# A change to a kernel

A Trainium2 kernel in raw Bass. Each change is traced through the code before it is run; then its result is given, and at the end why.

## The inputs

The reference program's inputs, by name, type and shape:

~~~text
x: float32 [32, 128, 512]
cond_1024: float32 [32, 512]
L0_cond_ln_g: float32 [512]
L0_cond_ln_b: float32 [512]
L0_cond_Wg: float32 [512, 512]
L0_cond_bg: float32 [512]
L0_cond_Wb: float32 [512, 512]
L0_cond_bb: float32 [512]
L0_cond_Wqkv: float32 [1536, 512]
L0_cond_bqkv: float32 [1536]
L0_cond_Wp: float32 [512, 512]
L0_cond_bp: float32 [512]
L0_cond_W1: float32 [2048, 512]
L0_cond_b1: float32 [2048]
L0_cond_W2: float32 [512, 2048]
L0_cond_b2: float32 [512]
L1_cond_norm1_w: float32 [512]
L1_cond_film1_w: float32 [512, 1024]
L1_cond_film1_b: float32 [1024]
L1_cond_q_w: float32 [512, 512]
L1_cond_q_b: float32 [512]
L1_cond_k_w: float32 [512, 512]
L1_cond_k_b: float32 [512]
L1_cond_v_w: float32 [512, 512]
L1_cond_v_b: float32 [512]
L1_cond_proj_w: float32 [512, 512]
L1_cond_proj_b: float32 [512]
L1_cond_norm2_w: float32 [512]
L1_cond_film2_w: float32 [512, 1024]
L1_cond_film2_b: float32 [1024]
L1_cond_mlp_w1: float32 [512, 2048]
L1_cond_mlp_b1: float32 [2048]
L1_cond_mlp_w2: float32 [2048, 512]
L1_cond_mlp_b2: float32 [512]
~~~

## The kernel

This version passes the check below. Parts that the changes do not touch are left out, as marked.

~~~python
import concourse.bass as bass
from concourse import mybir
from contextlib import ExitStack
F32 = mybir.dt.float32
F32R = mybir.dt.float32r
BF16 = mybir.dt.bfloat16
ALU = mybir.AluOpType
ACT = mybir.ActivationFunctionType
AX = mybir.AxisListType
P = 128
D = 512
C = D // P
NB = 32
GB = 4
GT = GB * P
NG = NB // GB
# ... lines 17 to 23 left out
EPS_LN, EPS_RMS = 1e-5, 1e-6
# ... lines 25 to 30 left out
def wait(engine, sem, value):
    if isinstance(value, int) and value <= 0:
        return
    engine.wait_ge(sem, value)
# ... lines 35 to 38 left out
def bank_uses(g, pos):
    return 8 * g + 2 + pos // 2
# ... lines 41 to 45 left out
def block_pair_kernel(nc, xt, cond_t, cols_d, bp0_d, bv0_d, pb1_d, b2_d, wg_t, wb_t, wqkv, wp0,
                      film1, film2, wq1, wk1, wv1_t, wp1, w1, w2, out):
    with ExitStack() as ctx:
        base = 16512
        kib = 1024
        def at(name, shape, dt, offset):
            return nc.alloc_sbuf_tensor_at(name, shape, dt, offset=base + offset)
        class Run:
            def __init__(self, offset):
                self.offset = offset
            def __call__(self, name, shape, dt=F32):
                n = 1
                for s in shape[1:]:
                    n *= s
                t = at(name, shape, dt, self.offset)
                self.offset += -(-n * (2 if dt == BF16 else 4) // 32) * 32
                return t
        keep = Run(0)
        ident = keep("ident", [P, P])
        cols = keep("cols", [P, N_COLS])
        cond = keep("cond", [P, C, NB])
        st_at = keep.offset
# ... lines 68 to 74 stand in the diff
        neg_half = keep("neg_half", [P, GB])
        stats = keep("stats", [P, 6])
        mv1 = keep("mv1", [P, 2, 2])
        ve1 = keep("ve1", [P, 2])
# ... lines 79 to 82 left out
        rstd2 = keep("rstd2", [P, GB])
        neg_max = keep("neg_max", [P, 2, HM])
        sums = keep("sums", [P, 2, HEADS])
# ... lines 86 to 92 stand in the diff
        cb1 = keep("cb1", [P, D])
        b2 = keep("b2", [P, D])
        R0 = -(-keep.offset // 64) * 64
        run = Run(R0)
# ... lines 97 to 117 left out
        stage_at = run.offset
# ... lines 119 to 128 left out
        run = Run(R0 + 64 * kib)
        wqk_hi = run("wqk_hi", [P, 2, C, D], F32R)
        wqk_lo = run("wqk_lo", [P, 2, C, D], F32R)
# ... lines 132 to 165 stand in the diff
        gf1 = run("gf1", [P, GT])
        gf0 = at("gf0", [P, GT], F32, st_at)
        gf = [gf0, gf1]
        bank = [ctx.enter_context(nc.psum_tensor(f"bank{i}", [P, D], F32)) for i in range(8)]
        ps_g = bank[0:2]
# ... lines 171 to 175 left out
        x1_dram = nc.dram_tensor("x1_dram", (NB * P, D), F32).ap()
        x2_dram = nc.dram_tensor("x2_dram", (NB * P, D), F32).ap()
# ... lines 178 to 182 left out
        ln2_normed, braw, brstd, crstd = sem("ln2_normed"), sem("braw"), sem("brstd"), sem("crstd")
# ... lines 184 to 192 left out
        x1_out = [sem(f"x1_out{b}") for b in range(GB)]
# ... lines 194 to 201 left out
        proj_done, xr_ready, h1_ready = sem("proj_done"), sem("xr_ready"), sem("h1_ready")
        var2_ready, ln2_shifted, x1_ready = sem("var2_ready"), sem("ln2_shifted"), sem("x1_ready")
# ... lines 204 to 209 left out
        bx_in = [sem("bx_in0"), sem("bx_in1")]
        bxr_in = [sem(f"bxr_in{b}") for b in range(GB)]
        x2_out = [sem(f"x2_out{b}") for b in range(GB)]
        bssq, bvar, bxn, bcur = sem("bssq"), sem("bvar"), sem("bxn"), sem("bcur")
        bhi, blo = sem("bhi"), sem("blo")
        bg_full = [sem("bg_full0"), sem("bg_full1")]
        bg_free = [sem("bg_free0"), sem("bg_free1")]
        bs_done, bmax, bexp, btp, bpt = sem("bs_done"), sem("bmax"), sem("bexp"), sem("btp"), sem("bpt")
        bpv, brec, bxr, x2_ready = sem("bpv"), sem("brec"), sem("bxr"), sem("x2_ready")
        w1_in = [sem("w1_in0"), sem("w1_in1")]
        w1_hi_made, w1_lo_made = sem("w1_hi_made"), sem("w1_lo_made")
        w2_in = [sem("w2_in0"), sem("w2_in1")]
        w2_hi_made, w2_lo_made = sem("w2_hi_made"), sem("w2_lo_made")
        cx_in = [sem("cx_in0"), sem("cx_in1")]
        cxr_in = [sem(f"cxr_in{b}") for b in range(GB)]
        y_out = [sem(f"y_out{b}") for b in range(GB)]
        cssq, cvar, cxn, ccur = sem("cssq"), sem("cvar"), sem("cxn"), sem("ccur")
        ct_full, ct_free_act, ct_free_dve = sem("ct_full"), sem("ct_free_act"), sem("ct_free_dve")
        chi_act, chi_dve, clo = sem("chi_act"), sem("chi_dve"), sem("clo")
# ... lines 229 to 232 left out
        def tokens(dram, t):
            return dram[bass.ts(t, P), :]
        def weight(dram):
            return dram.rearrange("(k p) n -> p k n", p=P)
# ... lines 237 to 240 left out
        def loaded(n):
            return 16 * n
        @block.sync
        def _(sp):
            sp.dma_start(cols[:], cols_d).then_inc(consts_in, 16)
            sp.dma_start(cond[:], cond_t.rearrange("(k p) b -> p k b", p=P)).then_inc(consts_in, 16)
            sp.dma_start(wgb[:, 0], weight(wg_t)).then_inc(wgb_in, 16)
            sp.dma_start(wgb[:, 1], weight(wb_t)).then_inc(wgb_in, 16)
            for t in range(GB):
                sp.dma_start(xa[:, t], tokens(xt, t)).then_inc(x_in[t], 16)
            units = [wqkv[:, D:2 * D], wqkv[:, 0:D], wqkv[:, 2 * D:3 * D], wp0]
            for i in range(2):
                sp.dma_start(stage_a[:, i], weight(units[i])).then_inc(stage_in[i], 16)
            for row, src in ((bp0, bp0_d), (bv0, bv0_d), (cb1, pb1_d), (b2, b2_d)):
                sp.dma_start(row[:], src.partition_broadcast(P)).then_inc(rows_in, 16)
            for i in range(2, 4):
                sp.wait_ge(wa_lo_made, i - 1)
                sp.dma_start(stage_a[:, i % 2], weight(units[i])).then_inc(stage_in[i % 2], 16)
# ... lines 259 to 261 left out
            def load_x(g, b):
                wait(sp, hi_ready, GB * (g - 1) + b + 1)
                sp.dma_start(xa[:, b], tokens(xt, GB * g + b)).then_inc(x_in[b], 16)
            def load_xr(g, b):
                wait(sp, h1_ready, GB * g + b - 1)
                sp.dma_start(xra[:, b % 2], tokens(xt, GB * g + b)).then_inc(xr_in[b % 2], 16)
            def load_rows(g, b):
                wait(sp, ln2_shifted, GB * g + max(b - 1, 0))
                sp.dma_start(rows[:, b % 2], st_dram[bass.ds(GB * g + b, 1), :].partition_broadcast(P))\
                    .then_inc(rows_ld[b % 2], 16)
            def store_x1(g, b):
                sp.wait_ge(x1_ready, GB * g + b + 1)
                sp.dma_start(tokens(x1_dram, GB * g + b), h1[:, b]).then_inc(x1_out[b], 16)
            def finish(g):
                for b in range(GB):
                    load_rows(g, b)
                for b in range(GB):
                    store_x1(g, b)
# ... lines 280 to 290 left out
            sp.wait_ge(g_free[1], bank_uses(NG - 1, 13) + 1)
# ... lines 292 to 330 stand in the diff
                    sp.dma_start(stage_w1[:, 1], w1[3 * P:4 * P, :]).then_inc(w1_in[1], 16)
# ... lines 332 to 334 left out
            for b in range(GB):
# ... lines 336 to 359 stand in the diff
                for b in range(GB):
# ... lines 361 to 373 stand in the diff
            for b in range(GB):
                sp.wait_ge(y_out[b], 16 * NG)
        @block.tensor
        def _(pe):
            def split_product(dst, w_hi, w_lo, a_hi, a_lo, start, stop):
                nc.tensor.matmul(dst, w_hi, a_hi, start=start, stop=False)
                nc.tensor.matmul(dst, w_hi, a_lo, start=False, stop=False)
                return nc.tensor.matmul(dst, w_lo, a_hi, start=False, stop=stop)
# ... lines 382 to 399 left out
            def norm_t(g, b, pos, banks_full, banks_free, xn, slot, ready):
                i, n = pos % 2, bank_uses(g, pos)
                pe.wait_ge(ready, GB * (g + 1) + b + 1)
                wait(pe, banks_free[i], n)
                for c in range(C):
                    last = nc.tensor.transpose(ps_g[i][:, c * P:(c + 1) * P], xn[:, slot, c * P:(c + 1) * P], ident[:])
                last.then_inc(banks_full[i], 1)
# ... lines 407 to 410 left out
            def qk(g, m, pos, offset):
                i = pos % 2
                pe.wait_ge(g_free[i], bank_uses(g, pos))
# ... lines 414 to 418 left out
            def values(g, b, pos, ks):
                i = pos % 2
                if ks[0] == 0:
                    pe.wait_ge(g_free[i], bank_uses(g, pos))
# ... lines 423 to 455 left out
            def recip_t(g, b):
                pe.wait_ge(rec_ready, GB * g + b + 1)
                wait(pe, h1_ready, GB * g + b)
# ... lines 459 to 462 left out
            def project(g, b, ks):
                if ks[0] == 0:
                    pe.wait_ge(o_hi_ready, GB * g + b + 1)
                    pe.wait_ge(o_lo_ready, GB * g + b + 1)
                    pe.wait_ge(r_copied, GB * g + b + 1)
                for k in ks:
                    last = split_product(ps_r[:], o_hi[:, b % 2, k, :], o_lo[:, b % 2, k, :], wp_hi[:, k, :],
                                         wp_lo[:, k, :], k == 0, k == C - 1)
                if ks[-1] == C - 1:
                    last.then_inc(proj_done, 1)
            def body(g, first, last):
# ... lines 474 to 491 left out
                for u in range(UNITS):
# ... lines 493 to 502 left out
                    if b > 0 and m >= 2:
# ... lines 504 to 506 left out
                        project(g, b - 1, [0, 1] if m == 2 else [2, 3])
                    if u + 2 < UNITS:
                        scores(g, u + 2)
# ... lines 510 to 519 stand in the diff
                last.then_inc(wvp_done, 1)
            pe.wait_ge(g_free[1], bank_uses(NG - 1, 13) + 1)
# ... lines 522 to 534 left out
            pe.wait_ge(h1_ready, NB)
            for c in range(C):
                last = nc.tensor.transpose(ps_r[:, c * P:(c + 1) * P], fv1[:, c * P:(c + 1) * P], ident[:])
# ... lines 538 to 544 stand in the diff
                i = pos % 2
                pe.wait_ge(bg_free[i], bank_uses(g, pos))
                for k in range(C):
                    n = slice(m * P, (m + 1) * P)
# ... lines 549 to 554 stand in the diff
                pe.wait_ge(bg_free[0], bank_uses(g, 8 + 2 * b) + 1)
                wait(pe, x2_ready, t - 1)
                nc.tensor.matmul(bank[6 + b % 2][:], ptb[:, b % 2, :], vb[:, b, :], start=True, stop=True)\
                    .then_inc(bpv, 1)
            def body_b(g, first, last):
                pe.wait_ge(bhi, GB * g + GB)
                pe.wait_ge(blo, GB * g + GB)
# ... lines 562 to 567 left out
                    qk_b(g, m, 2 * m + 1, 0)
# ... lines 569 to 576 stand in the diff
                    wait(pe, bexp, t - 1)
                    tok = slice(b * P, (b + 1) * P)
                    for k in range(C):
# ... lines 580 to 597 stand in the diff
                t = GB * g + b
                pe.wait_ge(cxn, t + 1)
                wait(pe, ct_free_act if b % 2 else ct_free_dve, 2 * g + b // 2)
                for c in range(C):
# ... lines 602 to 610 stand in the diff
                for k in range(C):
                    last = split_product(bank[f % 2][:], w1_hi[:, k, f * P:(f + 1) * P], w1_lo[:, k, f * P:(f + 1) * P],
                                         hc_hi[:, k, :], hc_lo[:, k, :], k == 0, k == C - 1)
                last.then_inc(up_done, 1)
            def down(g, f, first):
                n = FT * g + f
                if first and f % 2 == 0:
                    pe.wait_ge(w2_hi_made, f // 2 + 1)
                    pe.wait_ge(w2_lo_made, f // 2 + 1)
# ... lines 620 to 623 left out
                for b in range(GB):
                    tok = slice(b * P, (b + 1) * P)
                    last = split_product(bank[2 + b][:], g_hi[:, f % (LAG + 1), tok], g_lo[:, f % (LAG + 1), tok],
                                         w2_hi[:, f, :], w2_lo[:, f, :], f == 0, f == FT - 1)
                    if f == FT - 1:
                        last.then_inc(acc_done, 1)
# ... lines 630 to 636 stand in the diff
                for f in range(FT):
# ... lines 638 to 646 stand in the diff
        @block.scalar
        def _(act):
            act.wait_ge(film0_done, 1)
            nc.scalar.activation(fv0[:], ps_s[0][0:2 * NB, :], ACT.Identity).then_inc(film0_copied, 1)
            wa_dst = [wa_hi[:, :, D:2 * D], wa_hi[:, :, 0:D], wa_hi[:, :, 2 * D:3 * D], wp_hi[:]]
            def split_wa(i):
                act.wait_ge(stage_in[i % 2], 16 * (i // 2 + 1))
                nc.scalar.activation(wa_dst[i], stage_a[:, i % 2], ACT.Identity).then_inc(wa_hi_made, 1)
            split_wa(0)
            split_wa(1)
            def affine(src, dst, b, free, st=cur_st):
                for c in range(C):
# ... lines 659 to 672 stand in the diff
                norm_a(-1, b, 12 + b)
            split_wa(2)
            split_wa(3)
            def keys(g, m):
                if isinstance(g, int) and g == 0 and m == 0:
                    act.wait_ge(k_zeroed, 1)
                act.wait_ge(g_full[0], bank_uses(g, 2 * m) + 1)
# ... lines 680 to 699 left out
            def round_o(g, b):
                t = GB * g + b
                act.wait_ge(o_scaled, t + 1)
                wait(act, proj_done, t - 1)
                nc.scalar.activation(o_hi[:, b % 2], of[:], ACT.Identity).then_inc(o_hi_ready, 1)
# ... lines 705 to 720 left out
                        norm_a(g, b, [10, 12, 14, 15][b])
# ... lines 722 to 727 stand in the diff
                nc.scalar.activation(wqk_hi[:, i], raw_b[:, 2 + i], ACT.Identity).then_inc(wqk_hi_made, 1)
# ... lines 729 to 773 stand in the diff
                        act.wait_ge(w1_in[b % 2], 16 * (b // 2 + 1))
                        nc.scalar.activation(w1_hi[:, b, :], stage_w1[:, b % 2], ACT.Identity).then_inc(w1_hi_made, 1)
            groups(act, body_b)
            def squares_c(g, b):
                wait(act, cssq, GB * g + b)
                squares(g, b, xc, cx_in, cssq, cvar)
            def norm_c(g, b):
                t = GB * g + b
                act.wait_ge(ccur, g + 1)
                act.wait_ge(ct_full, t + 1)
                wait(act, clo, t - 1)
# ... lines 785 to 813 stand in the diff
            step = [0]
# ... lines 815 to 818 left out
            def low_half(dst, whole, high):
                return nc.vector.tensor_tensor(dst, whole, high.bitcast(F32), ALU.subtract)
            def table(st, c0):
                return st[:, :, c0:c0 + C].rearrange("p b c -> p c b")
            def mean_var(g, b):
                dve.wait_ge(x_in[b], loaded(g + 1))
# ... lines 825 to 845 left out
            def split_wa(i):
                dve.wait_ge(wa_hi_made, i + 1)
                low_half(wa_dst[i], stage_a[:, i % 2], wa_src[i]).then_inc(wa_lo_made, 1)
            split_wa(0)
            split_wa(1)
            def norm_low(t, b, high, low, dst, buf, src):
                dve.wait_ge(high, t + 1)
                tok = slice(b * P, (b + 1) * P)
                low_half(dst[:, :, tok], buf[:], src[:, :, tok]).then_inc(low, 1)
# ... lines 855 to 859 left out
            for i in range(2):
                nc.vector.tensor_copy(st_rows[:, i * D:(i + 1) * D], ps_t[i][0:NB, :]).then_inc(st_rows_made, 1)
# ... lines 862 to 910 left out
            def norm2(g, b):
                dve.wait_ge(rows_ld[b % 2], loaded(2 * g + b // 2 + 1))
                nc.vector.scalar_tensor_tensor(nb[:, b], h1[:, b], mv2[:, b, 0:1], rows[:, b % 2, 0:D], ALU.subtract,
                                               ALU.mult).then_inc(ln2_normed, 1)
            def add_x1(g, b):
                dve.wait_ge(rstd2_ready, g + 1)
                dve.wait_ge(ln2_shifted, GB * g + b + 1)
                nc.vector.scalar_tensor_tensor(h1[:, b], nb[:, b], rstd2[:, b:b + 1], h1[:, b], ALU.mult, ALU.add)\
                    .then_inc(x1_ready, 1)
            def body(g, first, last):
                for m in range(C):
                    if m == 0 and not first:
                        scale_o(g - 1, GB - 1)
                    dve.wait_ge(g_full[1], bank_uses(g, 2 * m + 1) + 1)
                    nc.vector.tensor_scalar(qa[:, m, :], ps_g[1][:], col("bq0", m), None, ALU.add).then_inc(g_free[1], 1)
# ... lines 926 to 944 left out
                for u in range(UNITS):
# ... lines 946 to 961 left out
                    if u == 1 and not first:
                        add_x1(g - 1, 3)
            groups(dve, body)
            scale_o(NG - 1, GB - 1)
# ... lines 966 to 982 stand in the diff
            dve.wait_ge(film1_t, 1)
            fl = ps_r[:].rearrange("p (c v b) -> p c v b", c=C, v=4)
            for i, (st, n) in enumerate(((st_f1, "1"), (st_f2, "2"))):
                then(nc.vector.tensor_tensor(tmp_a[:], fl[:, :, 2 * i, :], col_wide(f"f{n}scale"), ALU.add))
                then(nc.vector.tensor_scalar(tmp_a[:], tmp_a[:], 1.0, None, ALU.add))
# ... lines 988 to 1004 stand in the diff
                dve.wait_ge(bpv, t + 1)
                dve.wait_ge(bxr, t + 1)
# ... lines 1007 to 1018 stand in the diff
                    nc.vector.tensor_reduce(neg_max[:, b % 2, 0:1], ps_s[b % 2][:, 0:P], AX.X, ALU.max, negate=True)\
                        .then_inc(braw, 1)
# ... lines 1021 to 1038 stand in the diff
                dve.wait_ge(brec, GB * g + GB)
                residual_b(g, GB - 1)
            groups(dve, body_b)
            def norm_c(g, b):
                t = GB * g + b
                tok = slice(b * P, (b + 1) * P)
                if b % 2 == 0:
                    dve.wait_ge(ccur, g + 1)
                    dve.wait_ge(ct_full, t + 1)
                    wait(dve, clo, t - 1)
                    for c in range(C):
                        last = nc.vector.tensor_scalar(hfc_dve[:, c, :], bank[6][:, c * P:(c + 1) * P],
                                                       cur_st[:, b, c:c + 1], cur_st[:, b, C + c:C + c + 1], ALU.mult,
                                                       ALU.add)
                    last.then_inc(ct_free_dve, 1)
                    dve.wait_ge(ct_free_dve, 2 * g + b // 2 + 1)
                    nc.vector.tensor_copy(hc_hi[:, :, tok], hfc_dve[:]).then_inc(chi_dve, 1)
                    dve.wait_ge(chi_dve, 2 * g + b // 2 + 1)
                    low_half(hc_lo[:, :, tok], hfc_dve[:], hc_hi[:, :, tok]).then_inc(clo, 1)
# ... lines 1058 to 1073 stand in the diff
                    if f >= LAG + 1:
# ... lines 1075 to 1079 left out
                    nc.vector.tensor_copy(g_hi[:, r, :], gf[f % 2][:]).then_inc(g_hi_ready, 1)
# ... lines 1081 to 1090 stand in the diff
                    dve.wait_ge(cxr, t + 1)
                    nc.vector.tensor_tensor(xrc[:, b], bank[2 + b][:], xrc[:, b], ALU.add).then_inc(y_ready, 1)
            groups(dve, body_c)
        @block.gpsimd
        def _(pool):
            nc.gpsimd.memset(ident[:], 0.0).then_inc(consts_made, 1)
            nc.gpsimd.memset(neg_half[:], -0.5).then_inc(consts_made, 1)
# ... lines 1098 to 1106 stand in the diff
                pool.wait_ge(var_ready, 2 * t + 2)
                nc.gpsimd.tensor_tensor(rstd1[:, i:i + 1], ve1[:, i:i + 1], neg_half[:, 0:1], ALU.pow)\
                    .then_inc(rstd_ready, 1)
                wait_apart(pool, rstd_ready, t + 1, pool_passed)
                nc.gpsimd.tensor_scalar(xa[:, b], xa[:, b], mv1[:, i, 0:1], rstd1[:, i:i + 1], ALU.subtract,
                                        ALU.mult).then_inc(xn_ready, 1)
# ... lines 1113 to 1120 left out
            def add_bias(t, i, x, row, x_sem, count, ready):
                pool.wait_ge(x_sem, count)
                nc.gpsimd.tensor_tensor(x[:, i], x[:, i], row[:], ALU.add).then_inc(ready, 1)
            def finish(g):
                wait(pool, x1_ready, GB * g)
                pool.wait_ge(var2_ready, g + 1)
                nc.gpsimd.tensor_tensor(rstd2[:], ve2[:], neg_half[:], ALU.pow).then_inc(rstd2_ready, 1)
                for b in range(GB):
                    pool.wait_ge(ln2_normed, GB * g + b + 1)
                    nc.gpsimd.tensor_tensor(h1[:, b], h1[:, b], rows[:, b % 2, D:2 * D], ALU.add)\
                        .then_inc(ln2_shifted, 1)
            def body(g, first, last):
# ... lines 1133 to 1136 left out
                if not first:
                    finish(g - 1)
                for b in range(GB):
                    if b >= 2 and not last:
# ... lines 1141 to 1147 stand in the diff
                pool.wait_ge(var, t + 1)
                nc.gpsimd.tensor_tensor(rstd1[:, i:i + 1], ve1[:, i:i + 1], neg_half[:, 0:1], ALU.pow).then_inc(rr, 1)
                wait(pool, freed, freed_at)
# ... lines 1151 to 1184 stand in the diff
    import concourse.bacc as bacc
# ... lines 1186 to 1228 left out
~~~

## The check

Each version is built for the chip and then run in the instruction-level simulator with its race detector on. The run must end, and the outputs must be finite and agree with the reference within bounds. A version can fail by a data race, a semaphore race, a deadlock, NaN or inf, wrong values, a read of memory that it has not written, or a refusal by the build. The simulator fills memory that was never written with NaN and refuses most reads of bytes that still belong to an earlier tile.

## Change 1, to the kernel above

~~~diff
--- before.py
+++ after.py
@@ -68,7 +68,9 @@
         st_ln = keep("st_ln", [P, NB, 2 * C])
         st_f1 = keep("st_f1", [P, NB, 2 * C])
         st_f2 = keep("st_f2", [P, NB, 2 * C])
+        st_flat_at = keep.offset
         st_flat = keep("st_flat", [P, 2 * C, NB])
+        junk = at("junk", [P, D], BF16, st_flat_at)
         tmp_a = keep("tmp_a", [P, C, NB])
         tmp_b = keep("tmp_b", [P, C, NB])
         cur_st = keep("cur_st", [P, GB, 2 * C])
@@ -86,7 +88,6 @@
         rec = keep("rec", [P, HEADS])
         ssq = keep("ssq", [P, 2])
         ssq_rec = keep("ssq_rec", [P, 2])
-        junk = keep("junk", [P, D], BF16)
         rows_at = keep.offset
         bp0 = keep("bp0", [P, D])
         bv0 = keep("bv0", [P, D])
@@ -132,34 +133,41 @@
         wvp_hi = run("wvp_hi", [P, C, D], F32R)
         wvp_lo = run("wvp_lo", [P, C, D], F32R)
         assert run.offset == work_at
+        qb = run("qb", [P, C, GT])
+        kb = run("kb", [P, C, GT])
+        hb_at = run.offset
         hb_hi = run("hb_hi", [P, C, GT], F32R)
         hb_lo = run("hb_lo", [P, C, GT], F32R)
         xb = run("xb", [P, 2, D])
-        xnb = run("xnb", [P, 2, D])
-        hfb = run("hfb", [P, C, P])
-        qb = run("qb", [P, C, GT])
-        kb = run("kb", [P, C, GT])
+        xnb = run("xnb", [P, GB, D])
+        vb_at = run.offset
         vb = run("vb", [P, GB, D])
-        pb = run("pb", [P, 2, P])
-        ptb = run("ptb", [P, 2, P])
+        xrb_at = run.offset
+        assert xrb_at <= stage_at
         xrb = run("xrb", [P, GB, D])
+        stage_w1_at = run.offset
         stage_w1 = run("stage_w1", [P, 2, FF])
-        fv1 = run("fv1", [P, D])
         assert base + run.offset <= 229344
+        fv1 = at("fv1", [P, D], F32, rows_at)
+        pb = at("pb", [P, 2, P], F32, rows_at)
+        ptb = at("ptb", [P, 2, P], F32, rows_at + kib)
+        hfb = at("hfb", [P, C, P], F32, rows_at + 2 * kib)
         run = Run(R0)
         w1_hi = run("w1_hi", [P, C, FF], F32R)
         w1_lo = run("w1_lo", [P, C, FF], F32R)
         w2_hi = run("w2_hi", [P, FT, D], F32R)
         w2_lo = run("w2_lo", [P, FT, D], F32R)
-        hc_hi = run("hc_hi", [P, C, GT], F32R)
-        hc_lo = run("hc_lo", [P, C, GT], F32R)
-        xc = run("xc", [P, 2, D])
-        xnc = run("xnc", [P, GB, D])
+        assert run.offset == hb_at
+        hc_hi, hc_lo, xc, xnc = hb_hi, hb_lo, xb, xnb
+        run = Run(vb_at)
         hfc_act = run("hfc_act", [P, C, P])
+        stage_w2 = [None, run("stage_w2_1", [P, 2, D])]
+        assert run.offset <= xrb_at
+        xrc = at("xrc", [P, GB, D], F32, xrb_at)
+        run = Run(stage_w1_at)
         g_hi = run("g_hi", [P, LAG + 1, GT], F32R)
         g_lo = run("g_lo", [P, LAG + 1, GT], F32R)
-        xrc = run("xrc", [P, GB, D])
-        stage_w2 = run("stage_w2", [P, 2, 2, D])
+        stage_w2[0] = run("stage_w2_0", [P, 2, D])
         assert base + run.offset <= 229344
         run = Run(rows_at)
         hfc_dve = run("hfc_dve", [P, C, P])
@@ -292,39 +300,56 @@
             for i, w in enumerate((wv1_t, wp1, wq1, wk1)):
                 sp.dma_start(raw_b[:, i], weight(w)).then_inc(raw_in[i], 16)
             sp.dma_start(film_b[:, 0], weight(film1)).then_inc(film_in[0], 16)
-            sp.wait_ge(h1_ready, NB)
+            sp.wait_ge(proj_done, NB)
             sp.dma_start(film_b[:, 1], weight(film2)).then_inc(film_in[1], 16)
-            finish(NG - 1)
+            def load_bx(g, b, source=x1_dram, t=None):
+                wait(sp, bxn, GB * g + b - 1)
+                sp.dma_start(xb[:, b % 2], tokens(source, GB * g + b if t is None else t))\
+                    .then_inc(bx_in[b % 2], 16)
+            load_rows(NG - 1, 0)
+            load_rows(NG - 1, 1)
+            for b in range(GB):
+                sp.wait_ge(x1_out[b], 16 * (NG - 1))
+            for b in range(GB):
+                load_bx(0, b)
+            load_rows(NG - 1, 2)
+            load_rows(NG - 1, 3)
+            for b in range(GB):
+                store_x1(NG - 1, b)
             for b in range(GB):
                 sp.wait_ge(x1_out[b], 16 * NG)
-            def load_bx(g, b):
-                wait(sp, bxn, GB * g + b - 1)
-                sp.dma_start(xb[:, b % 2], tokens(x1_dram, GB * g + b)).then_inc(bx_in[b % 2], 16)
             def load_bxr(g, b):
                 wait(sp, x2_out[b], 16 * g)
                 sp.dma_start(xrb[:, b], tokens(x1_dram, GB * g + b)).then_inc(bxr_in[b], 16)
             def store_x2(g, b):
                 sp.wait_ge(x2_ready, GB * g + b + 1)
                 sp.dma_start(tokens(x2_dram, GB * g + b), xrb[:, b]).then_inc(x2_out[b], 16)
-            for b in range(GB):
-                load_bx(0, b)
+            def load_w2(i):
+                wait(sp, w2_lo_made, i - 1)
+                sp.dma_start(stage_w2[i % 2][:], weight(w2[2 * i * P:2 * (i + 1) * P, :]))\
+                    .then_inc(w2_in[i % 2], 16)
+            def load_next(g, b, last):
+                if last:
+                    sp.wait_ge(x2_out[b], 16)
+                    load_bx(NG, b, x2_dram, b)
+                else:
+                    load_bx(g + 1, b)
             def body_b(g, first, last):
-                if not last:
-                    load_bx(g + 1, 0)
-                    load_bx(g + 1, 1)
+                load_next(g, 0, last)
+                load_next(g, 1, last)
                 for b in range(GB):
                     load_bxr(g, b)
                 if first:
                     for k in range(2):
                         sp.dma_start(stage_w1[:, k], w1[k * P:(k + 1) * P, :]).then_inc(w1_in[k], 16)
-                if not last:
-                    load_bx(g + 1, 2)
+                load_next(g, 2, last)
+                load_next(g, 3, last)
+                if last:
+                    load_w2(0)
                 store_x2(g, 0)
                 if first:
                     sp.wait_ge(w1_lo_made, 1)
                     sp.dma_start(stage_w1[:, 0], w1[2 * P:3 * P, :]).then_inc(w1_in[0], 16)
-                if not last:
-                    load_bx(g + 1, 3)
                 store_x2(g, 1)
                 if first:
                     sp.wait_ge(w1_lo_made, 2)
@@ -336,24 +361,17 @@
                 sp.wait_ge(x2_out[b], 16 * NG)
             def load_cx(g, b):
                 wait(sp, cxn, GB * g + b - 1)
-                sp.dma_start(xc[:, b % 2], tokens(x2_dram, GB * g + b)).then_inc(cx_in[b % 2], 16)
+                sp.dma_start(xc[:, b % 2], tokens(x2_dram, GB * g + GB + b)).then_inc(cx_in[b % 2], 16)
             def load_cxr(g, b):
                 wait(sp, y_out[b], 16 * g)
                 sp.dma_start(xrc[:, b], tokens(x2_dram, GB * g + b)).then_inc(cxr_in[b], 16)
             def store_y(g, b):
                 sp.wait_ge(y_ready, GB * g + b + 1)
                 sp.dma_start(tokens(out, GB * g + b), xrc[:, b]).then_inc(y_out[b], 16)
-            def load_w2(i):
-                wait(sp, w2_lo_made, i - 1)
-                sp.dma_start(stage_w2[:, i % 2], weight(w2[2 * i * P:2 * (i + 1) * P, :]))\
-                    .then_inc(w2_in[i % 2], 16)
-            for b in range(2):
-                load_cx(0, b)
-            for i in range(2):
-                load_w2(i)
-            for b in range(2, GB):
-                load_cx(0, b)
+            sp.wait_ge(bxn, NB + GB)
             def body_c(g, first, last):
+                if first:
+                    load_w2(1)
                 if not first:
                     for b in range(GB):
                         store_y(g - 1, b)
@@ -361,13 +379,13 @@
                     load_cxr(g, b)
                 if not last:
                     for b in range(2):
-                        load_cx(g + 1, b)
+                        load_cx(g, b)
                 if first:
                     for i in range(2, FT // 2):
                         load_w2(i)
                 if not last:
                     for b in range(2, GB):
-                        load_cx(g + 1, b)
+                        load_cx(g, b)
             groups(sp, body_c)
             for b in range(GB):
                 store_y(NG - 1, b)
@@ -510,10 +528,11 @@
                 attend(g, UNITS - 1)
             groups(pe, body)
             recip_t(NG - 1, GB - 1)
-            project(NG - 1, GB - 1, range(C))
             pe.wait_ge(raw_in[0], 16)
             pe.wait_ge(raw_in[1], 16)
             for i in range(C):
+                if i == 1:
+                    project(NG - 1, GB - 1, range(C))
                 for k in range(C):
                     last = nc.tensor.matmul(bank[2 + i][:], raw_b[:, 0, k, i * P:(i + 1) * P], raw_b[:, 1, k, :],
                                             start=(k == 0), stop=(k == C - 1))
@@ -538,7 +557,7 @@
             last.then_inc(film1_t, 1)
             pe.wait_ge(cb_made, 1)
             def norm_b(g, b, pos):
-                norm_t(g, b, pos, bg_full, bg_free, xnb, b % 2, bxn)
+                norm_t(g, b, pos, bg_full, bg_free, xnb, b, bxn)
             for b in range(GB):
                 norm_b(-1, b, 12 + b)
             def qk_b(g, m, pos, which):
@@ -549,6 +568,13 @@
                     last = split_product(ps_g[i][:], wqk_hi[:, which, k, n], wqk_lo[:, which, k, n], hb_hi[:, k, :],
                                          hb_lo[:, k, :], k == 0, k == C - 1)
                 last.then_inc(bg_full[i], 1)
+            def values_b(g, b):
+                tok = slice(b * P, (b + 1) * P)
+                pe.wait_ge(bg_free[0], bank_uses(g, 8 + 2 * b))
+                for k in range(C):
+                    last = split_product(ps_g[0][:], hb_hi[:, k, tok], hb_lo[:, k, tok], wvp_hi[:, k, :],
+                                         wvp_lo[:, k, :], k == 0, k == C - 1)
+                last.then_inc(bg_full[0], 1)
             def attend_b(g, b):
                 t = GB * g + b
                 pe.wait_ge(bpt, t + 1)
@@ -569,8 +595,10 @@
                 if first:
                     pe.wait_ge(wvp_hi_made, C)
                     pe.wait_ge(wvp_lo_made, C)
+                values_b(g, 0)
                 for b in range(GB):
                     t = GB * g + b
+                    norm_b(g, b, 9 + 2 * b)
                     if b == 0:
                         pe.wait_ge(bg_free[0], bank_uses(g, 6) + 1)
                         pe.wait_ge(bg_free[1], bank_uses(g, 7) + 1)
@@ -580,18 +608,13 @@
                         s = nc.tensor.matmul(ps_s[b % 2][:, 0:P], qb[:, k, tok], kb[:, k, tok], start=(k == 0),
                                              stop=(k == C - 1))
                     s.then_inc(bs_done, 1)
-                    pe.wait_ge(bg_free[0], bank_uses(g, 8 + 2 * b))
-                    for k in range(C):
-                        v = split_product(ps_g[0][:], hb_hi[:, k, tok], hb_lo[:, k, tok], wvp_hi[:, k, :],
-                                          wvp_lo[:, k, :], k == 0, k == C - 1)
-                    v.then_inc(bg_full[0], 1)
+                    if b < GB - 1:
+                        values_b(g, b + 1)
+                    if b > 0:
+                        attend_b(g, b - 1)
                     pe.wait_ge(bexp, t + 1)
                     wait(pe, bpt, t - 1)
                     nc.tensor.transpose(ps_t[b % 2][:, 0:P], pb[:, b % 2, :], ident[:]).then_inc(btp, 1)
-                    if not last:
-                        norm_b(g, b, 9 + 2 * b)
-                    if b > 0:
-                        attend_b(g, b - 1)
                 attend_b(g, GB - 1)
             groups(pe, body_b)
             def norm_c(g, b):
@@ -602,9 +625,8 @@
                     last = nc.tensor.transpose(bank[6 + b % 2][:, c * P:(c + 1) * P], xnc[:, b, c * P:(c + 1) * P],
                                                ident[:])
                 last.then_inc(ct_full, 1)
-            pe.wait_ge(x2_ready, NB)
-            for b in range(GB):
-                norm_c(0, b)
+            pe.wait_ge(bg_free[0], bank_uses(NG - 1, 14) + 1)
+            pe.wait_ge(bg_free[1], bank_uses(NG - 1, 15) + 1)
             def up(g, f):
                 n = FT * g + f
                 wait(pe, gelu_done, n - 1)
@@ -630,7 +652,9 @@
                 if f < FT - 1:
                     last.then_inc(down_done, 1)
             def body_c(g, first, last):
-                pe.wait_ge(clo, GB * g + GB)
+                if first:
+                    pe.wait_ge(blo, NB + GB)
+                wait(pe, clo, GB * g)
                 if first:
                     pe.wait_ge(w1_hi_made, C)
                     pe.wait_ge(w1_lo_made, C)
@@ -638,9 +662,11 @@
                     up(g, f)
                     if f >= LAG:
                         down(g, f - LAG, first)
+                if first:
+                    pe.wait_ge(x2_ready, NB)
                 if not last:
                     for b in range(GB):
-                        norm_c(g + 1, b)
+                        norm_c(g, b)
                 for f in range(FT - LAG, FT):
                     down(g, f, first)
             groups(pe, body_c)
@@ -659,14 +685,18 @@
                     last = nc.scalar.activation(dst[:, c, :], src[:, c * P:(c + 1) * P], ACT.Identity,
                                                 bias=st[:, b, C + c:C + c + 1], scale=st[:, b, c:c + 1])
                 last.then_inc(free, 1)
-            def norm_split(g, b, pos, full, free, cur, low, high, buf, dst):
+            def scale_norm(g, b, pos, full, free, cur, low, buf):
                 i, n = pos % 2, bank_uses(g, pos)
                 act.wait_ge(cur, g + 2)
                 act.wait_ge(full[i], n + 1)
                 wait(act, low, GB * (g + 1) + b)
                 affine(ps_g[i], buf, b, free[i])
-                act.wait_ge(free[i], n + 1)
+            def round_norm(g, b, pos, free, high, buf, dst):
+                act.wait_ge(free[pos % 2], bank_uses(g, pos) + 1)
                 nc.scalar.activation(dst[:, :, b * P:(b + 1) * P], buf[:], ACT.Identity).then_inc(high, 1)
+            def norm_split(g, b, pos, full, free, cur, low, high, buf, dst):
+                scale_norm(g, b, pos, full, free, cur, low, buf)
+                round_norm(g, b, pos, free, high, buf, dst)
             def norm_a(g, b, pos):
                 norm_split(g, b, pos, g_full, g_free, cur_ready, lo_ready, hi_ready, hf, h_hi)
             for b in range(GB):
@@ -722,6 +752,14 @@
             groups(act, body)
             copy_r(NG - 1, GB - 1)
             round_o(NG - 1, GB - 1)
+            def squares(g, b, x, x_sem, sum_sem, var_sem):
+                act.wait_ge(x_sem[b % 2], loaded(2 * g + b // 2 + 1))
+                wait(act, var_sem, GB * g + b - 1)
+                nc.scalar.activation(junk[:], x[:, b % 2], ACT.Square, accum_out=ssq[:, b % 2:b % 2 + 1])\
+                    .then_inc(sum_sem, 1)
+            def squares_b(g, b):
+                wait(act, bssq, GB * g + b)
+                squares(g, b, xb, bx_in, bssq, bvar)
             act.wait_ge(s_done, UNITS * NG)
             for i in range(2):
                 act.wait_ge(raw_in[2 + i], 16)
@@ -729,45 +767,35 @@
             for i in range(C):
                 act.wait_ge(wvp_done, i + 1)
                 nc.scalar.activation(wvp_hi[:, i], bank[2 + i][:], ACT.Identity).then_inc(wvp_hi_made, 1)
-            act.wait_ge(x1_ready, NB)
-            for b in range(GB):
-                act.wait_ge(x1_out[b], 16 * NG)
+            for b in range(GB):
+                squares_b(0, b)
             act.wait_ge(film1_done, 1)
+            act.wait_ge(xr_ready, NB)
             nc.scalar.activation(fv1[:], ps_g[0][:], ACT.Identity).then_inc(film1_copied, 1)
-            def squares(g, b, x, x_sem, sum_sem, var_sem):
-                act.wait_ge(x_sem[b % 2], loaded(2 * g + b // 2 + 1))
-                wait(act, var_sem, GB * g + b - 1)
-                nc.scalar.activation(junk[:], x[:, b % 2], ACT.Square, accum_out=ssq[:, b % 2:b % 2 + 1])\
-                    .then_inc(sum_sem, 1)
             def norm_b(g, b, pos):
                 norm_split(g, b, pos, bg_full, bg_free, bcur, blo, bhi, hfb, hb_hi)
-            def squares_b(g, b):
-                wait(act, bssq, GB * g + b)
-                squares(g, b, xb, bx_in, bssq, bvar)
-            squares_b(0, 0)
-            for b in range(GB):
-                if b + 1 < GB:
-                    squares_b(0, b + 1)
+            for b in range(GB):
                 norm_b(-1, b, 12 + b)
+            def copy_vb(g, b):
+                act.wait_ge(bg_full[0], bank_uses(g, 8 + 2 * b) + 1)
+                nc.scalar.activation(vb[:, b, :], ps_g[0][:], ACT.Identity).then_inc(bg_free[0], 1)
             def body_b(g, first, last):
-                if not last:
-                    squares_b(g + 1, 0)
                 for m in range(C):
                     act.wait_ge(bg_full[0], bank_uses(g, 2 * m) + 1)
                     nc.scalar.activation(kb[:, m, :], ps_g[0][:], ACT.Identity, bias=col("bk1", m))\
                         .then_inc(bg_free[0], 1)
+                    squares_b(g + 1, m)
+                copy_vb(g, 0)
                 for b in range(GB):
                     t = GB * g + b
+                    scale_norm(g, b, 9 + 2 * b, bg_full, bg_free, bcur, blo, hfb)
                     act.wait_ge(bmax, t + 1)
                     wait(act, btp, t - 1)
                     nc.scalar.activation(pb[:, b % 2, :], ps_s[b % 2][:, 0:P], ACT.Exp, scale=INV_SQRT_D,
                                          bias=neg_max[:, b % 2, 1:2], accum_out=sums[:, b % 2, 0:1]).then_inc(bexp, 1)
-                    act.wait_ge(bg_full[0], bank_uses(g, 8 + 2 * b) + 1)
-                    nc.scalar.activation(vb[:, b, :], ps_g[0][:], ACT.Identity).then_inc(bg_free[0], 1)
-                    if not last:
-                        norm_b(g, b, 9 + 2 * b)
-                        if b + 1 < GB:
-                            squares_b(g + 1, b + 1)
+                    round_norm(g, b, 9 + 2 * b, bg_free, bhi, hfb, hb_hi)
+                    if b < GB - 1:
+                        copy_vb(g, b + 1)
                     if first:
                         if b == 0:
                             act.wait_ge(wqk_lo_made, 2)
@@ -785,29 +813,22 @@
                 affine(bank[7], hfc_act, b, ct_free_act)
                 act.wait_ge(ct_free_act, 2 * g + b // 2 + 1)
                 nc.scalar.activation(hc_hi[:, :, b * P:(b + 1) * P], hfc_act[:], ACT.Identity).then_inc(chi_act, 1)
-            act.wait_ge(x2_ready, NB)
-            squares_c(0, 0)
-            squares_c(0, 1)
-            squares_c(0, 2)
-            squares_c(0, 3)
-            norm_c(0, 1)
-            norm_c(0, 3)
             def body_c(g, first, last):
                 for f in range(FT):
                     n = FT * g + f
                     if first and f < FT // 2:
                         act.wait_ge(w2_in[f % 2], 16 * (f // 2 + 1))
-                        nc.scalar.activation(w2_hi[:, 2 * f:2 * f + 2, :], stage_w2[:, f % 2], ACT.Identity)\
+                        nc.scalar.activation(w2_hi[:, 2 * f:2 * f + 2, :], stage_w2[f % 2][:], ACT.Identity)\
                             .then_inc(w2_hi_made, 1)
                     act.wait_ge(up_done, n + 1)
                     wait(act, g_lo_ready, n - 1)
                     nc.scalar.activation(gf[f % 2][:], bank[f % 2][:], ACT.Gelu, bias=cols[:, B1_COL + f:B1_COL + f + 1])\
                         .then_inc(gelu_done, 1)
                     if not last and f % 2 == 1 and 3 <= f < 3 + 2 * GB:
-                        squares_c(g + 1, (f - 3) // 2)
+                        squares_c(g, (f - 3) // 2)
                 if not last:
-                    norm_c(g + 1, 1)
-                    norm_c(g + 1, 3)
+                    norm_c(g, 1)
+                    norm_c(g, 3)
             groups(act, body_c)
         @block.vector
         def _(dve):
@@ -966,17 +987,27 @@
             low_o(NG - 1, GB - 1)
             residual(NG - 1, GB - 1)
             mean_var2(NG - 1)
+            def mean_square(g, b, sum_sem, xn_sem, var_sem):
+                dve.wait_ge(sum_sem, GB * g + b + 1)
+                wait(dve, xn_sem, GB * g + b - 1)
+                nc.vector.tensor_scalar(ve1[:, b % 2:b % 2 + 1], ssq[:, b % 2:b % 2 + 1], 1.0 / D, EPS_RMS, ALU.mult,
+                                        ALU.add).then_inc(var_sem, 1)
+            norm2(NG - 1, 0)
+            norm2(NG - 1, 1)
             for i in range(2):
                 dve.wait_ge(wqk_hi_made, i + 1)
                 low_half(wqk_lo[:, i], raw_b[:, 2 + i], wqk_hi[:, i]).then_inc(wqk_lo_made, 1)
-            for b in range(0, GB, 2):
-                for i in range(2):
-                    norm2(NG - 1, b + i)
-                for i in range(2):
-                    add_x1(NG - 1, b + i)
             for i in range(C):
                 dve.wait_ge(wvp_hi_made, i + 1)
                 low_half(wvp_lo[:, i], bank[2 + i][:], wvp_hi[:, i]).then_inc(wvp_lo_made, 1)
+            for b in range(GB):
+                mean_square(0, b, bssq, bxn, bvar)
+            for b in range(2):
+                add_x1(NG - 1, b)
+            for b in range(2, GB):
+                norm2(NG - 1, b)
+            for b in range(2, GB):
+                add_x1(NG - 1, b)
             dve.wait_ge(rows_in, 64)
             dve.wait_ge(bvp_done, 1)
             nc.vector.tensor_tensor(cb1[:], ps_g[1][:], cb1[:], ALU.add).then_inc(cb_made, 1)
@@ -988,17 +1019,9 @@
                 nc.vector.tensor_tensor(table(st, 0), tmp_a[:], col_wide(f"norm{n}"), ALU.mult)
                 then(nc.vector.tensor_tensor(table(st, C), fl[:, :, 2 * i + 1, :], col_wide(f"f{n}shift"), ALU.add))
             nc.vector.memset(tmp_b[:, 0, 0:1], 0.0).then_inc(st1_made, 1)
-            def mean_square(g, b, sum_sem, xn_sem, var_sem):
-                dve.wait_ge(sum_sem, GB * g + b + 1)
-                wait(dve, xn_sem, GB * g + b - 1)
-                nc.vector.tensor_scalar(ve1[:, b % 2:b % 2 + 1], ssq[:, b % 2:b % 2 + 1], 1.0 / D, EPS_RMS, ALU.mult,
-                                        ALU.add).then_inc(var_sem, 1)
             def norm_low_b(g, b):
                 norm_low(GB * g + b, b, bhi, blo, hb_lo, hfb, hb_hi)
-            mean_square(0, 0, bssq, bxn, bvar)
-            for b in range(GB):
-                if b + 1 < GB:
-                    mean_square(0, b + 1, bssq, bxn, bvar)
+            for b in range(GB):
                 norm_low_b(0, b)
             def residual_b(g, b):
                 t = GB * g + b
@@ -1007,12 +1030,11 @@
                 nc.vector.scalar_tensor_tensor(xrb[:, b], bank[6 + b % 2][:], ssq_rec[:, b % 2:b % 2 + 1], xrb[:, b],
                                                ALU.mult, ALU.add).then_inc(x2_ready, 1)
             def body_b(g, first, last):
-                if not last:
-                    mean_square(g + 1, 0, bssq, bxn, bvar)
                 for m in range(C):
                     dve.wait_ge(bg_full[1], bank_uses(g, 2 * m + 1) + 1)
                     nc.vector.tensor_scalar(qb[:, m, :], ps_g[1][:], col("bq1", m), None, ALU.add)\
                         .then_inc(bg_free[1], 1)
+                    mean_square(g + 1, m, bssq, bxn, bvar)
                 for b in range(GB):
                     t = GB * g + b
                     dve.wait_ge(bs_done, t + 1)
@@ -1021,18 +1043,18 @@
                     dve.wait_ge(braw, t + 1)
                     nc.vector.tensor_scalar(neg_max[:, b % 2, 1:2], neg_max[:, b % 2, 0:1], INV_SQRT_D, None, ALU.mult)\
                         .then_inc(bmax, 1)
+                    if b < GB - 1:
+                        norm_low_b(g + 1, b)
                     dve.wait_ge(btp, t + 1)
                     wait(dve, bpv, t - 1)
                     nc.vector.tensor_copy(ptb[:, b % 2, :], ps_t[b % 2][:, 0:P]).then_inc(bpt, 1)
+                    if b == GB - 1:
+                        norm_low_b(g + 1, b)
                     wait(dve, x2_ready, t - 1)
                     nc.vector.reciprocal(ssq_rec[:, b % 2:b % 2 + 1], sums[:, b % 2, 0:1]).then_inc(brec, 1)
                     if b > 0:
                         dve.wait_ge(brec, t)
                         residual_b(g, b - 1)
-                    if not last:
-                        norm_low_b(g + 1, b)
-                        if b + 1 < GB:
-                            mean_square(g + 1, b + 1, bssq, bxn, bvar)
                     if first:
                         dve.wait_ge(w1_hi_made, b + 1)
                         low_half(w1_lo[:, b, :], stage_w1[:, b % 2], w1_hi[:, b, :]).then_inc(w1_lo_made, 1)
@@ -1058,16 +1080,12 @@
                 else:
                     dve.wait_ge(chi_act, 2 * g + b // 2 + 1)
                     low_half(hc_lo[:, :, tok], hfc_act[:], hc_hi[:, :, tok]).then_inc(clo, 1)
-            for b in range(GB):
-                mean_square(0, b, cssq, cxn, cvar)
-            for b in range(GB):
-                norm_c(0, b)
             def body_c(g, first, last):
                 for f in range(FT):
                     n = FT * g + f
                     if first and f < FT // 2:
                         dve.wait_ge(w2_hi_made, f + 1)
-                        low_half(w2_lo[:, 2 * f:2 * f + 2, :], stage_w2[:, f % 2], w2_hi[:, 2 * f:2 * f + 2, :])\
+                        low_half(w2_lo[:, 2 * f:2 * f + 2, :], stage_w2[f % 2][:], w2_hi[:, 2 * f:2 * f + 2, :])\
                             .then_inc(w2_lo_made, 1)
                     r = f % (LAG + 1)
                     dve.wait_ge(gelu_done, n + 1)
@@ -1081,10 +1099,10 @@
                     dve.wait_ge(g_hi_ready, n + 1)
                     low_half(g_lo[:, r, :], gf[f % 2][:], g_hi[:, r, :]).then_inc(g_lo_ready, 1)
                     if not last and f % 2 == 0 and 4 <= f < 4 + 2 * GB:
-                        mean_square(g + 1, (f - 4) // 2, cssq, cxn, cvar)
+                        mean_square(g, (f - 4) // 2, cssq, cxn, cvar)
                 if not last:
                     for b in range(GB):
-                        norm_c(g + 1, b)
+                        norm_c(g, b)
                 for b in range(GB):
                     t = GB * g + b
                     dve.wait_ge(acc_done, t + 1)
@@ -1098,9 +1116,10 @@
             pool.wait_ge(consts_made, 2)
             nc.gpsimd.affine_select(out=ident[:], in_=ident[:], compare_op=ALU.not_equal, fill=1.0, base=0,
                                     pattern=[[-1, P]], channel_multiplier=1).then_inc(consts_made, 1)
-            def scales(g, table, cur, used):
+            def scales(g, table, cur, used, row=None):
                 wait(pool, used, GB * g)
-                nc.gpsimd.tensor_copy(cur_st[:], table[:, bass.ds(GB * g, GB), :]).then_inc(cur, 1)
+                nc.gpsimd.tensor_copy(cur_st[:], table[:, bass.ds(GB * g if row is None else row, GB), :])\
+                    .then_inc(cur, 1)
             def norm_a(g, b):
                 t = GB * g + b
                 i = b % 2
@@ -1141,7 +1160,6 @@
                         norm_a(g + 1, b)
                     add_bias(GB * g + b, b % 2, xra, bp0, xr_in[b % 2], loaded(2 * g + b // 2 + 1), xr_ready)
             groups(pool, body)
-            finish(NG - 1)
             def norm_rms(g, b, x, xn, slot, var, ready, freed, freed_at, rr):
                 t = GB * g + b
                 i = b % 2
@@ -1151,34 +1169,37 @@
                 wait_apart(pool, rr, t + 1, pool_passed)
                 nc.gpsimd.tensor_scalar(xn[:, slot], x[:, i], rstd1[:, i:i + 1], None, ALU.mult).then_inc(ready, 1)
             def norm_b(g, b):
-                norm_rms(g, b, xb, xnb, b % 2, bvar, bxn, bhi, GB * g + b - 1, brstd)
+                norm_rms(g, b, xb, xnb, b, bvar, bxn, bhi, GB * (g - 1) + b + 1, brstd)
+            for b in range(GB):
+                norm_b(0, b)
+            finish(NG - 1)
             pool.wait_ge(st1_made, 1)
             pool.wait_ge(cb_made, 1)
             scales(0, st_f1, bcur, bhi)
-            for b in range(GB):
-                norm_b(0, b)
             def body_b(g, first, last):
-                if not last:
+                if last:
+                    scales(NG, st_f2, bcur, bhi, 0)
+                else:
                     scales(g + 1, st_f1, bcur, bhi)
-                    norm_b(g + 1, 0)
-                for b in range(GB):
+                norm_b(g + 1, 0)
+                norm_b(g + 1, 1)
+                add_bias(GB * g, 0, xrb, cb1, bxr_in[0], loaded(g + 1), bxr)
+                norm_b(g + 1, 2)
+                add_bias(GB * g + 1, 1, xrb, cb1, bxr_in[1], loaded(g + 1), bxr)
+                norm_b(g + 1, 3)
+                for b in range(2, GB):
                     add_bias(GB * g + b, b, xrb, cb1, bxr_in[b], loaded(g + 1), bxr)
-                    if b + 1 < GB and not last:
-                        norm_b(g + 1, b + 1)
             groups(pool, body_b)
             def norm_c(g, b):
                 norm_rms(g, b, xc, xnc, b, cvar, cxn, clo, GB * g, crstd)
-            pool.wait_ge(x2_ready, NB)
-            scales(0, st_f2, ccur, clo)
-            for b in range(GB):
-                norm_c(0, b)
+            pool.wait_ge(blo, NB + GB)
             def body_c(g, first, last):
                 for b in range(GB):
                     add_bias(GB * g + b, b, xrc, b2, cxr_in[b], loaded(g + 1), cxr)
                 if not last:
-                    scales(g + 1, st_f2, ccur, clo)
+                    scales(g, st_f2, ccur, clo, GB * g + GB)
                     for b in range(GB):
-                        norm_c(g + 1, b)
+                        norm_c(g, b)
             groups(pool, body_c)
 def kernel(**inputs):
     import numpy as np
~~~

### Trace

1. The hunks, in order.
- `junk` moves onto the bytes of `st_flat`.
- Phase B layout: `xnb` grows to 4 slots. `fv1`, `pb`, `ptb`, `hfb` alias `rows_at`. `hc_hi, hc_lo, xc, xnc` become the `hb`/`xb`/`xnb` tensors. `hfc_act` and `stage_w2[1]` lie over `vb`, `xrc` over `xrb`, `g_hi`, `g_lo` over `stage_w1`, with `stage_w2[0]` behind them.
- SP: the `film2` load waits on `proj_done`; `load_bx(0, b)` moves inside the old `finish`; `load_next` feeds phase C's first group through `bx_in`; `load_w2(0)` moves early; `load_cx` is re-indexed.
- PE: `project` moves into the `wvp` loop; `values_b` is new; `norm_b` always runs; the phase C entry waits change.
- ACT: `norm_split` is cut in two; `squares_b(0, b)` moves before the `x1_ready`/`x1_out` waits, which go; `x2_ready >= NB` goes.
- DVE and Pool: the same reordering; `scales` gains `row`.

2. Space and asserts. Before `work_at` lie 64 KiB, then `wqk_hi` and `wqk_lo` (16 KiB each) and `wvp_hi`, `wvp_lo` (8 each): 112 KiB. `qb`, `kb` add 16: `hb_at` = R0 + 128 KiB, if the omitted lines add nothing. With FF = 2048 and FT = 16 (both defined in omitted lines) the four weights are 4 × 32 = 128 KiB, so the assert agrees. Then `hb` 16, `xb` 4, `xnb` 8, `vb` 8, `xrb` 8, `stage_w1` 16: end at 188 KiB. The old run held 16+4+4+2+16+8+1+1+8+16+2 = 78 KiB after 112, ending at 190, and R0 shrank by 1 KiB, so B fits. In C, `hfc_act` 2 + `stage_w2_1` 4 = 6 ≤ 8. From 172 KiB: `g_hi` and `g_lo` take 4·(LAG+1) KiB, plus 4. The old C ended at 128+16+4+8+2+4(LAG+1)+8+8 = 174 + 4(LAG+1); the new ends at 176 + 4(LAG+1), less 1 for R0: a net growth of 1 KiB. LAG and `N_COLS` are not printed, so the byte total cannot be formed. `xrb_at` = R0 + 164 KiB against `stage_at`, whose value is left out.

3. Are `xb` and `xnb` free when phase B first writes them? `load_bx(0, 0)` has `wait(sp, bxn, -1)`, skipped. SP has passed `proj_done >= NB` and `x1_out[b] >= 16·7`. In the old code these writes came after `x1_out[b] >= 16·NG`. Now `h1`, `nb` and `rows` are still live while `xb` (R0+144 to 148 KiB) and `xnb` (148 to 156) are written. The phase A layout is left out, so overlap is undecided.

4. Does the hand-over deadlock? SP issues `load_rows(7,0)`, `(7,1)`, needing `ln2_shifted >= 28`, met by `finish(6)`. `load_bx(0,2)` needs `bxn >= 1`. Pool's `norm_b(0,0)` needs `bvar >= 1`; DVE's `mean_square(0,0)` needs `bssq >= 1`, after `wvp_hi_made` 4; ACT's `squares_b(0,0)` needs `bx_in[0] >= 16`. `wvp_done` comes from PE after `raw_in`; `project(7,3)` needs only `round_o` and `low_o`, which precede. Pool's freed wait is `bhi >= 4·(−1)+b+1 ≤ 0`, skipped. ACT's `squares_b(0,2)` needs `bx_in[0] >= 32` and `bvar >= 1`: met. DVE's `mean_square(0,2)` needs `bxn >= 1`. Pool then runs `finish(7)`: `ln2_normed` 29, 30 exist; `ln2_shifted` 29, 30 release `load_rows(7,2)`, `(7,3)`; DVE's `add_x1`, `norm2(7,2..3)` follow. The chain completes.

5. `fv1` on `bp0` (2 KiB at `rows_at`). The last reader, Pool's `add_bias`, gives `xr_ready` 32, and `act.wait_ge(xr_ready, NB)` closes it. `pb` overwrites `fv1`'s first KiB after PE's transposes of `fv1`: the Exp waits `bmax`, from `bs_done`, a later matmul, and the Trainium skill (TensorE) states matmuls complete in program order. `ptb` follows `btp` likewise. `hfb` lies on `bv0`; its write follows `bg_full`, after PE's `h1_ready >= NB`, and `bv0`'s reader is left out.

6. Bank counts. `bank_uses(g,pos) = 8g+2+pos//2`. Bank 0 takes positions 0,2,4,6 (k) and 8,10,12,14 (`values_b`); bank 1 takes 1..7 (q) and 9..15 (`norm_b`): eight each, now also in the last group. The exit waits are 8·7+2+7+1 = 66 = 2 + 64 on both. The counts match.

7. Is `hb_hi` overwritten while PE reads it? `round_norm(g,b)` writes token block b after the Exp, which follows `bs_done` t+1; `values_b(g,b)` was issued before those scores. `norm_low_b` waits `bhi`. Closed by `act.wait_ge(bmax, t + 1)`. `scale_norm` waits `blo >= 4(g+1)+b`; DVE's `norm_low_b(g+1,b−1)` needs only `bhi`. ACT at b: `round_norm(b)`, `copy_vb(b+1)` needs `values_b(b+1)`, issued before `pe.wait_ge(bexp)`. `attend_b(b−1)` waits `x2_ready >= t−1` with its own t, which DVE produced one trip earlier. No cycle.

8. `copy_vb(g,0)` against the previous group's reads of `vb`: its `bg_full` comes from a matmul after `attend_b(g−1,3)`. Closed. `xnb` slot b is rewritten after `bhi >= 4g+b+1` for group g+1, so the transpose of group g is done. `scales(g+1)` waits `bhi >= 4g+4`, after all `affine` reads. The DVE `reciprocal` reads `sums` after `btp`, itself after `bexp`. Is that read ordered before the Exp at t+2 rewrites the slot? That Exp waits `bmax` t+3, a later DVE result, and lines 1017 to 1018 region is printed only in part; the `braw` wait at trip t+1 lies between, and `dve.wait_ge(brec, t)` at the next trip closes it.

9. `load_w2(0)` in the last B group writes `stage_w2[0]`, 4(LAG+1) KiB past the start of `stage_w1`. The readers of `stage_w1` end with `w1_lo_made` 4, in group 0, just before `residual_b(0,3)`. SP has waited `x2_out[b] >= 16·7`, stores that followed `x2_ready` values far later on DVE. DVE has no printed wait on `w1_lo_made`, but the Trainium skill (PSUM) gives its queue as strict FIFO; many waited results lie between, so the order holds in practice. `load_w2(1)` over `vb` follows `x2_out[b] >= 16·NG`, hence `bpv` 32.

10. Phase C entry on ACT, with `act.wait_ge(x2_ready, NB)` removed. At f = 0 ACT waits `w2_in[0] >= 16` and writes `w2_hi[:, 0:2]`, R0+64 to 68 KiB, over `wqk_hi`, last read by `qk_b(7)`; ACT has seen later `bg_full`. Blocks up to f = 7 reach R0+96, still `wqk`. `w2_lo` covers 96 to 128: `wvp`, `qb`, `kb`; DVE has seen `bpv` 32 before. PE's `up` writes banks 0/1 after the waits of 66. `down` writes banks 2 to 5, which hold `ps_s`/`ps_t` by an omitted mapping. `down(0,0)` needs `w2_lo_made`, issued by DVE after its `ptb` copy, `brec` and `residual_b(7,3)`, and `g_lo`, so readers have ended. `g_hi` lies on `stage_w1` only.

11. `gf1` and `hfc_dve` start at `rows_at`: `hfc_dve` on `pb`/`ptb`, `gf1` on `hfb` if it follows directly. Gelu f = 1 writes `gf1` after `up_done` 2, after `pe.wait_ge(blo, NB + GB)`: 36 = 4 + 32 `norm_low_b` calls. Closed. `gf0` at `st_at` covers `st_ln` and `st_f1`; Pool's last `st_f1` read precedes `bcur` 9, which ACT awaited. `junk` (1 KiB) fits `st_flat` (8·32·4 = 1 KiB).

12. Phase C indices. `load_cx(0,0)` skips its wait but follows `bxn >= 36` and reads block 4; `load_cx(6,3)` reads block 31. `load_bx(NG,b)` waits `bxn >= 31+b` and `x2_out[b] >= 16`; `squares_b(8,m)` expects `loaded(17)`, the 17th load. `squares_c(0,0)` rewrites `ssq` after `up_done`, after `blo` 36. `scales(g, st_f2, …, 4g+4)` waits `clo >= 4g`; at g = 0 Pool waited `blo` 36. `norm_c(g)` on PE follows all `up(g)`, and banks 6/7 wait `x2_ready >= NB`. Pool's `xnc` write waits `clo >= 4g`, covering group g−1's transposes. The rows and counts agree.

13. Weighing. No printed line yields a fault. The open points are the unseen phase A layout under `xb`/`xnb`, the relaxed `film2` wait and the 1 KiB growth. The riskiest printed access is Gelu into `gf1` over `hfb`, closed by `pe.wait_ge(blo, NB + GB)`. The forecast is a pass, with a data race the likeliest alternative.

Verdict before the run: it passes the check (chance of passing: 57 in 100).

### Result

The version passed the check.

## Why change 1 passed

A near version read memory that it had not written, or went out of bounds:

~~~text
RuntimeError: Attempt to read data for sbuf tensor hc_hi_127 (id: 84) accessed memory that's potentially conflicting with
  - hb_hi_112 (line 52, 
~~~

From that version to this one:

~~~diff
--- before.py
+++ after.py
@@ -159,8 +159,6 @@
         w2_lo = run("w2_lo", [P, FT, D], F32R)
         assert run.offset == hb_at
-        hc_hi = run("hc_hi", [P, C, GT], F32R)
-        hc_lo = run("hc_lo", [P, C, GT], F32R)
-        xc = run("xc", [P, 2, D])
-        xnc = run("xnc", [P, GB, D])
+        hc_hi, hc_lo, xc, xnc = hb_hi, hb_lo, xb, xnb
+        run = Run(vb_at)
         hfc_act = run("hfc_act", [P, C, P])
         stage_w2 = [None, run("stage_w2_1", [P, 2, D])]
~~~

The change removes phase C's prologue, where `norm_c(0, b)` wrote `hc_hi` and `hc_lo` under their own names in the passing kernel. Group 0 of phase C is now normalised in the last trip of phase B. `load_bx(NG, b, x2_dram, b)` fetches it, `round_norm(g, b, 9 + 2 * b, bg_free, bhi, hfb, hb_hi)` writes `hb_hi`, and `norm_low_b(g + 1, b)` writes `hb_lo`. PE's first `up` reads `hc_hi[:, k, :]` before any `norm_c` has written it.

`pe.wait_ge(blo, NB + GB)` orders that read: 4 + 32 = 36 increments. `hc_hi, hc_lo, xc, xnc = hb_hi, hb_lo, xb, xnb` makes writer and reader one tensor.

The near version allocated `hc_hi = run("hc_hi", [P, C, GT], F32R)` after `assert run.offset == hb_at`: the same bytes under a second name that nothing had written. The simulator refused the read of `hc_hi_127` as conflicting with `hb_hi_112`. The message as printed names no instruction; the reader is likely the first matmul of `up`. The rule comes from the check and the message: most reads of bytes that still belong to an earlier tile are refused, this one among them. Offsets and shapes match in both versions, so the near version would likely read the intended values on a chip (not run).

The trace in hindsight. Right outcome, with the main risk untested. Step 1 lists the `hc_hi`/`hb_hi` aliasing, but no step asks who writes `hc_hi` before the first `up`. Step 11 counts `blo` 36 only for `gf1`, which step 13 ranks riskiest. Steps 4, 6 and 7 carried the forecast.

Step 12 is false in "`squares_b(8,m)` expects `loaded(17)`": that holds for m = 0, 1; m = 2, 3 expect `loaded(18)`. Step 4 is false in "`project(7,3)` needs only `round_o` and `low_o`": `project` also has `pe.wait_ge(r_copied, GB * g + b + 1)`, and `copy_r(NG - 1, GB - 1)`, which likely gives it, stands before `round_o` on ACT. Step 8 is false in saying that lines 1017 to 1018 are printed only in part: the diff prints both.

Steps 2, 3, 5 and 10 rested on left-out lines (`FF`, `FT`, `LAG`, `stage_at`, the phase A layout, `bv0`'s reader, the bank mapping). The pass settles, for the simulator, the space asserts, the early `xb`/`xnb` writes and the `film2` wait.

To carry over. When a change moves a phase's first group into the previous phase's last trip, check for each buffer handed over that the first read uses the same tensor as the write, not a second allocation on the same bytes, and count the wait that orders the two.
